# Separable sine-filter long convolutions around a Haar soft-threshold layer, four batches

A Trainium2 kernel in Tile, and a series of changes to it. Each change is traced through the code, then its result is given.

Three sine-MLP filters are built in regions that `part` cuts from the tile `z`, and each is stored zero-padded in `pads` so that one strided DMA yields a Toeplitz operand. `convolutions` runs two separable convolution layers per channel, writes first-level Haar pairs to `keep`, and carries them on through the eight slices of `sd` into `coef`. `mixing` multiplies the coefficients by `wmix` on TensorE, scales and soft-thresholds them and fills `z`; `inverse` undoes the Haar transform and runs the third layer, or parks a channel in `late` for `convolution`. All stages after the first two filters are registered with `at(tick, place, ...)` and called in sorted order of tick, place and registration, and that program order fixes every data dependency. Rotating tiles share small tags such as `res` (1 slot), `mid` and `co` (2), `y` (3) and `mm` (4 PSUM banks).

## The inputs

The reference program's inputs, by name, type and shape:

~~~text
x: float32 [4, 64, 256, 256]
L0_conv_z: float32 [1, 256, 33]
L0_conv_Xw1: float32 [33, 64]
L0_conv_Xb1: float32 [64]
L0_conv_Xw2: float32 [64, 64]
L0_conv_Xb2: float32 [64]
L0_conv_Xw3: float32 [64, 64]
L0_conv_Xb3: float32 [64]
L0_conv_Xwo: float32 [64, 64]
L0_conv_Xfreq: float32 [1, 64]
L0_conv_Yw1: float32 [33, 64]
L0_conv_Yb1: float32 [64]
L0_conv_Yw2: float32 [64, 64]
L0_conv_Yb2: float32 [64]
L0_conv_Yw3: float32 [64, 64]
L0_conv_Yb3: float32 [64]
L0_conv_Ywo: float32 [64, 64]
L0_conv_Yfreq: float32 [1, 64]
L0_conv_bias: float32 [64]
L1_conv_z: float32 [1, 256, 33]
L1_conv_Xw1: float32 [33, 64]
L1_conv_Xb1: float32 [64]
L1_conv_Xw2: float32 [64, 64]
L1_conv_Xb2: float32 [64]
L1_conv_Xw3: float32 [64, 64]
L1_conv_Xb3: float32 [64]
L1_conv_Xwo: float32 [64, 64]
L1_conv_Xfreq: float32 [1, 64]
L1_conv_Yw1: float32 [33, 64]
L1_conv_Yb1: float32 [64]
L1_conv_Yw2: float32 [64, 64]
L1_conv_Yb2: float32 [64]
L1_conv_Yw3: float32 [64, 64]
L1_conv_Yb3: float32 [64]
L1_conv_Ywo: float32 [64, 64]
L1_conv_Yfreq: float32 [1, 64]
L1_conv_bias: float32 [64]
L2_conv_v: float32 [2, 1, 1, 256, 256]
L2_conv_conv_w: float32 [2, 64, 64]
L2_conv_tau: float32 [2, 1, 1, 256, 256]
L3_conv_z: float32 [1, 256, 33]
L3_conv_Xw1: float32 [33, 64]
L3_conv_Xb1: float32 [64]
L3_conv_Xw2: float32 [64, 64]
L3_conv_Xb2: float32 [64]
L3_conv_Xw3: float32 [64, 64]
L3_conv_Xb3: float32 [64]
L3_conv_Xwo: float32 [64, 64]
L3_conv_Xfreq: float32 [1, 64]
L3_conv_Yw1: float32 [33, 64]
L3_conv_Yb1: float32 [64]
L3_conv_Yw2: float32 [64, 64]
L3_conv_Yb2: float32 [64]
L3_conv_Yw3: float32 [64, 64]
L3_conv_Yb3: float32 [64]
L3_conv_Ywo: float32 [64, 64]
L3_conv_Yfreq: float32 [1, 64]
L3_conv_bias: float32 [64]
~~~

## The kernel

This version passes the check below.

~~~python
import math
import numpy as np
import concourse.bass as bass
import concourse.tile as tile
from concourse import mybir
from concourse._compat import with_exitstack
F32 = mybir.dt.float32
F32R = mybir.dt.float32r
AF = mybir.ActivationFunctionType
ALU = mybir.AluOpType
PSUM = bass.MemoryType.PSUM
DRAM = bass.MemoryType.DRAM
B, C, S, EMB, ORD = 4, 64, 256, 33, 64
P = 128
ROW = S + P
GT = 4
EARLY = 4
BUFS = {"res": 1, "y": 3, "co": 2}
INV_2PI = float(np.float32(1.0 / (2.0 * math.pi)))
MAGIC = float(1.5 * 2.0**23)
C1 = 6.28125
C2 = 2028.0 / 2.0**20
C3 = float(np.float32(2.0 * math.pi - C1 - C2))
PI_IN = float(np.nextafter(np.float32(math.pi), np.float32(0)))
def ap(t, offset, dims):
    return bass.AP(tensor=t.tensor, offset=t.offset + offset, ap=dims)
@with_exitstack
def conv_seq_kernel(ctx, tc, x, fz, fw, bias, decay, haar, haar_row, factors, vt, taut, wmix, out):
    nc = tc.nc
    const = ctx.enter_context(tc.tile_pool(name="const", bufs=1))
    dram = ctx.enter_context(tc.tile_pool(name="dram", bufs=1, space=DRAM))
    zpool = ctx.enter_context(tc.tile_pool(name="zpool", bufs=1))
    tp = ctx.enter_context(tc.tile_pool(name="toep", bufs=5))
    io = ctx.enter_context(tc.tile_pool(name="io", bufs=2))
    mx = ctx.enter_context(tc.tile_pool(name="mx", bufs=2))
    psm = ctx.enter_context(tc.tile_pool(name="psm", bufs=4, space=PSUM))
    psx = ctx.enter_context(tc.tile_pool(name="psx", bufs=2, space=PSUM))
    hb = const.tile([P, P], F32R, name="hb")
    hbr = const.tile([P, P], F32R, name="hbr")
    hrow = const.tile([P, 2, P], F32, name="hrow")
    hsinv, ident = hrow[:, 0, :], hrow[:, 1, :]
    wb = const.tile([P, 2, P], F32, name="wb")
    bsb = const.tile([P, 3, C], F32, name="bsb")
    z = zpool.tile([P, 2, S, C], F32, name="z")
    sd = zpool.tile([P, 8, 2, 2, P], F32, name="sd")
    keep = [dram.tile([C, P, 2, 2, P], F32, name=f"keep{b}") for b in range(B)]
    coef = [dram.tile([2, C, P, S], F32, name=f"coef{b}") for b in range(B)]
    scales = dram.tile([S // 4 // GT, P, 2, GT, 16], F32, name="scales")
    pads = [dram.tile([C, 2, ROW], F32, name=f"pad{layer}") for layer in range(3)]
    late = dram.tile([B, C, P, 2, S], F32, name="late")
    room = z.rearrange("p h r c -> p (h r c)")
    free = [0]
    def part(n, parts=P):
        free[0] += n
        return room[:parts, free[0] - n : free[0]]
    dsb = part(S + 1)
    def filters(layer, queue):
        fz_sb, fw_sb = part(S + P, EMB), part(3 * P + 4)
        par = 3 * P
        st = {}
        def load():
            nc.sync.dma_start(fz_sb, fz[layer])
            queue.dma_start(fw_sb, fw[layer])
        def begin(n):
            ps = bank(f"fp{layer}_{n}").rearrange("p m s -> p (m s)")[:, :S]
            if n == 0:
                nc.tensor.matmul(ps, fz_sb[:, S:], fz_sb[:, :S], start=True, stop=True)
            else:
                nc.tensor.matmul(ps, fw_sb[:, (n - 1) * P : n * P], st["h"], start=True, stop=True)
            u, k = st["u"], st["k"] = part(S), part(S)
            nc.vector.tensor_scalar(
                u, ps, fw_sb[:, par + n : par + n + 1], fw_sb[:, par + 3 : par + 4], ALU.add, ALU.mult
            )
            nc.vector.tensor_scalar(k, u, INV_2PI, MAGIC, ALU.mult, ALU.add)
            nc.vector.tensor_scalar(k, k, -MAGIC, None, ALU.add)
        def finish(n):
            u, k, h = st["u"], st["k"], part(S)
            for c in (C1, C2, C3):
                nc.vector.scalar_tensor_tensor(u, k, -c, u, ALU.mult, ALU.add)
            nc.vector.tensor_scalar(u, u, PI_IN, -PI_IN, ALU.min, ALU.max)
            nc.scalar.activation(h, u, AF.Sin)
            st["h"] = h
        def end():
            ps = bank(f"fo{layer}").rearrange("p m s -> p (m s)")[:, :S]
            nc.tensor.matmul(ps, fw_sb[:, 2 * P : 3 * P], st["h"], start=True, stop=True)
            f = part(ROW)
            nc.vector.memset(f[:, S:], 0.0)
            nc.vector.scalar_tensor_tensor(f[:, :S], ps, dsb[:, S:], dsb[:, :S], ALU.mult, ALU.mult)
            for axis, queue in enumerate((nc.scalar, nc.sync)):
                queue.dma_start(pads[layer][:, axis, :], f[axis * C : (axis + 1) * C])
            st["f"] = f
        def warm(n):
            ps = psx.tile([P, 2, S], F32, name=f"warm{layer}", tag="mix")
            for i in range(n):
                nc.tensor.matmul(ps[:, i % 2, :], st["f"][:, :P], st["f"][:, :S], start=True, stop=True)
        steps = [(lambda n=n, do=do: do(n)) for n in range(3) for do in (begin, finish)]
        return [load, *steps, end, warm]
    def constants():
        signs, hbt = part(P), part(P)
        nc.sync.dma_start(hbt, haar[0])
        nc.sync.dma_start(signs, haar[1])
        nc.sync.dma_start(hrow, haar_row)
        nc.vector.memset(wb, 0.0)
        for r in range(2):
            nc.sync.dma_start(wb[r * C : (r + 1) * C, r, :], wmix)
        nc.scalar.copy(hb, signs)
        nc.scalar.copy(hbr, hbt)
    def tables():
        free[0] = S + 1
        vts, fac = (part(2 * 16 * S // 4).rearrange("p (i g k) -> p i g k", i=2, k=16) for _ in range(2))
        def load():
            nc.sync.dma_start(vts[:, 0], vt)
            nc.sync.dma_start(vts[:, 1], taut)
            nc.sync.dma_start(fac, factors)
        def scale(i):
            nc.vector.tensor_mul(vts[:, i], vts[:, i], fac[:, i])
            nc.sync.dma_start(
                scales[:, :, i].rearrange("n p g j -> p n (g j)"), vts[:, i].rearrange("p (n g) j -> p n (g j)", g=GT)
            )
        return [load, lambda: scale(0), lambda: scale(1)]
    def toeplitz(layer, c, name):
        t = tp.tile([P, 2, S], F32, name=name, tag="toep")
        nc.sync.dma_start(t, ap(pads[layer], c * 2 * ROW, [[1, P], [ROW, 2], [1, S]]))
        return t
    def bank(name):
        return psm.tile([P, 2, S], F32, name=name, tag="mm")
    def contract(ps, src, t):
        for m in range(2):
            nc.tensor.matmul(ps[:, m, :], src[:, 0, m * P : (m + 1) * P], t[:, ::-1], start=True, stop=False)
            nc.tensor.matmul(ps[:, m, P:], src[:, 1, m * P : (m + 1) * P], t[:, : P - 1 : -1], start=False, stop=True)
    def first(b, st, key, layer, new):
        def run(c):
            s = st[c]
            ps = bank(f"p{new}_{b}_{c}")
            contract(ps, s[key], s[layer][:, 0, :])
            a = io.tile([P, 2, S], F32, name=f"{new}_{b}_{c}", tag="mid")
            nc.scalar.copy(a, ps)
            s[new] = a
        return run
    def second(b, st, key, layer, res, new, tag, ahead=None):
        def run(c):
            s = st[c]
            if ahead is not None:
                s[ahead] = toeplitz(ahead, c, f"t{ahead}_{b}_{c}")
            ps = bank(f"p{new}_{b}_{c}")
            contract(ps, s[key], s[layer][:, 1, :])
            y = io.tile([P, 2, S], F32, name=f"{new}_{b}_{c}", tag=tag, bufs=BUFS[tag])
            nc.vector.scalar_tensor_tensor(y, s[res], bsb[:, layer, c : c + 1], ps, ALU.mult, ALU.add)
            s[new] = y
        return run
    def butterfly(b):
        d = mx.tile([P, 2, C], F32, name=f"bfly_{b}", tag="mag")
        nc.vector.tensor_sub(d, z[:, :, 0, :], z[:, :, 1, :])
        nc.vector.tensor_add(z[:, :, 0, :], z[:, :, 0, :], z[:, :, 1, :])
        nc.vector.tensor_copy(z[:, :, 1, :], d)
    events = []
    def at(tick, place, run, unit):
        events.append((tick, place, len(events), run, unit))
    def stream(stages, ticks):
        for unit, tick in enumerate(ticks):
            for s, stage in enumerate(stages):
                if stage is not None:
                    at(tick + s, -s, stage, unit)
    def convolutions(b, ticks, borders=()):
        st = {}
        def after(tick, n):
            for border in borders:
                left = sum(t < border + 2 for t in ticks) // 4
                if left - 2 <= n < left and tick >= border:
                    return border + 3 * (tick - border)
            return tick
        def load(c):
            xt = io.tile([P, 2, S], F32, name=f"x_{b}_{c}", tag="in", bufs=3)
            nc.sync.dma_start(xt, x[b, c].rearrange("(k p) w -> p k w", p=P))
            st[c] = {"x": xt, 0: toeplitz(0, c, f"t0_{b}_{c}")}
        last_second = second(b, st, "a1", 1, "y0", "y1", "res")
        def pairs(c):
            last_second(c)
            v = st.pop(c)["y1"].rearrange("p k (w e) -> p k w e", e=2)
            t = sd[:, c % 8]
            nc.vector.tensor_add(t[:, :, 0, :], v[:, :, :, 0], v[:, :, :, 1])
            nc.vector.tensor_sub(t[:, :, 1, :], v[:, :, :, 0], v[:, :, :, 1])
            nc.scalar.dma_start(keep[b][c], t)
        def levels(steps):
            def run(n):
                t = sd[:, n % 2 * 4 : n % 2 * 4 + 4]
                for step in steps:
                    v = t[:, :, :, 0, :].rearrange("p c k (w e) -> p (c k) w e", e=2 * step)
                    even, odd = v[:, :, :, 0], v[:, :, :, step]
                    nc.vector.tensor_sub(odd, even, odd)
                    nc.vector.scalar_tensor_tensor(even, even, 2.0, odd, ALU.mult, ALU.subtract)
            return run
        parts = {}
        def split(c):
            w = parts[c] = mx.tile([P, 2, 2, S], F32R, name=f"sp_{b}_{c}", tag="sp", bufs=1)
            t = sd[:, c % 8].rearrange("p k e w -> p k (e w)")
            nc.scalar.copy(w[:, 0], t)
            nc.vector.tensor_tensor(w[:, 1], t, w[:, 0].bitcast(F32), ALU.subtract)
        def down(c):
            ps = bank(f"pz_{b}_{c}")
            flat = "p k w -> p (k w)"
            for i in range(2):
                nc.tensor.matmul(ps.rearrange(flat), hbr, parts[c][:, i].rearrange(flat), start=(i == 0), stop=(i == 1))
            t = io.tile([P, 2, S], F32, name=f"co_{b}_{c}", tag="co", bufs=BUFS["co"])
            nc.scalar.copy(t, ps)
            nc.sync.dma_start(coef[b][:, c].rearrange("k p w -> p k w"), t)
        stream(
            [load, first(b, st, "x", 0, "a0"), second(b, st, "a0", 0, "x", "y0", "y", ahead=1), first(b, st, "y0", 1, "a1"), pairs],
            ticks,
        )
        for n in range(C // 4):
            end = ticks[4 * n + 3] + 4
            for s, steps in enumerate([(1,), (2, 4), (8, 16, 32, 64)]):
                at(after(end + 1 + s, n), 1, levels(steps), n)
            for j in range(4):
                at(after(end + 3 + j, n), 2, split, 4 * n + j)
                at(after(end + 4 + j, n), 2, down, 4 * n + j)
        return after(ticks[-1] + 11, C // 4 - 1)
    def mixing(b, start, n_act):
        st = {}
        def load(g):
            f = mx.tile([P, 2, S], F32, name=f"f_{b}_{g}", tag="f", bufs=3)
            nc.sync.dma_start(f, coef[b].rearrange("k c p w -> (k c) p w")[:, 2 * g : 2 * g + 2])
            st[g] = {"f": f}
            if g % GT == 0:
                t = mx.tile([P, 2, GT, 16], F32, name=f"vt_{b}_{g}", tag="vt")
                nc.sync.dma_start(t, scales[g // GT])
                st["vt", g // GT] = t
        def scale(g, i):
            return st["vt", g // GT][:, i, g % GT, :]
        def over(g, i, n):
            return scale(g, i)[:, :n].unsqueeze(2).to_broadcast([P, n, C])
        def mix(g):
            f = st[g]["f"]
            ps = psx.tile([P, 2, 2, S], F32, name=f"px_{b}_{g}", tag="mix")
            for q in range(2):
                for h in range(2):
                    nc.tensor.matmul(
                        ps[:, h, q, :],
                        f[:, q, h * P : (h + 1) * P],
                        wb.rearrange("p r n -> p (r n)"),
                        start=True,
                        stop=True,
                    )
            if g == 0:
                one, two = ps[:, :, 0, :P], ps[:, :, 0, P:]
                d = mx.tile([P, 2, P], F32, name=f"d_{b}", tag="mag")
                nc.vector.tensor_copy(d, two)
                nc.vector.tensor_sub(two, one, d)
                nc.vector.tensor_add(one, one, d)
            f4 = mx.tile([P, 16, C], F32, name=f"f4_{b}_{g}", tag="f4")
            px = ps.rearrange("p h q (r i o) -> p (h q r i) o", r=2, i=2)
            n = 16 - n_act
            nc.vector.tensor_tensor(f4[:, :n], px[:, :n], over(g, 0, n), ALU.mult)
            for j in range(n, 16):
                nc.scalar.mul(f4[:, j], px[:, j], scale(g, 0)[:, j : j + 1])
            st[g]["f4"] = f4
        def shrink(g):
            f4 = st[g]["f4"]
            mag = mx.tile([P, 16, C], F32, name=f"mag_{b}_{g}", tag="mag")
            nc.scalar.activation(mag, f4, AF.Abs)
            nc.scalar.activation(f4, f4, AF.Sign)
            nc.vector.tensor_sub(mag, mag, over(g, 1, 16))
            st[g]["mag"] = mag
        def signed(g):
            mag = st[g]["mag"]
            nc.vector.scalar_tensor_tensor(mag, mag, 0.0, st[g]["f4"], ALU.max, ALU.mult)
        def add(g):
            parts = st.pop(g)["mag"].rearrange("p (h r i) o -> p h r i o", h=2, i=2)
            nc.vector.tensor_add(z[:, :, 4 * g : 4 * g + 4, :], parts[:, :, :, 0, :], parts[:, :, :, 1, :])
        for g in range(S // 4):
            at(start + g - 2, 0, load, g)
            for s, stage in enumerate([mix, shrink, signed, add]):
                at(start + g + s, -1 - s, stage, g)
    def inverse(b, start, put_off):
        st = {}
        def fetch(c):
            if c == 0:
                butterfly(b)
            r = mx.tile([P, 2, 2, P], F32, name=f"r_{b}_{c}", tag="f", bufs=3)
            nc.sync.dma_start(r, keep[b][c])
            a = mx.tile([P, 2, 2, P], F32, name=f"zc_{b}_{c}", tag="mag")
            nc.scalar.copy(a, z[:, :, :, c].rearrange("p h (i k) -> p h k i", k=2))
            st[c] = {"r": r, "z": a}
        def rows(c):
            a = st[c]["z"]
            ps = psm.tile([P, 2, 2, P], F32, name=f"pw_{b}_{c}", tag="mm")
            for m in range(2):
                nc.tensor.matmul(ps[:, m, 0, :], a[:, 0, m, :], hsinv, start=True, stop=True)
                nc.tensor.transpose(ps[:, m, 1, :], a[:, 1, m, :], ident)
            w = mx.tile([P, 2, 2, 2, P], F32R, name=f"w_{b}_{c}", tag="f4")
            nc.scalar.copy(w[:, 0], ps)
            nc.vector.tensor_tensor(w[:, 1], ps, w[:, 0].bitcast(F32), ALU.subtract)
            st[c]["w"] = w
            if c not in put_off:
                st[c][2] = toeplitz(2, c, f"t2_{b}_{c}")
        def cols(c):
            ps = psm.tile([P, 2, 2, P], F32, name=f"pu_{b}_{c}", tag="mm")
            flat = "p m e w -> p (m e w)"
            for i in range(2):
                nc.tensor.matmul(
                    ps.rearrange(flat), hb, st[c]["w"][:, i].rearrange(flat), start=(i == 0), stop=(i == 1)
                )
            t = io.tile([P, 2, 2, P], F32, name=f"t_{b}_{c}", tag="res", bufs=BUFS["res"])
            nc.vector.scalar_tensor_tensor(t, st[c]["r"], 0.5, ps, ALU.mult, ALU.add)
            u = io.tile([P, 2, S], F32, name=f"u_{b}_{c}", tag="y", bufs=BUFS["y"])
            v = u.rearrange("p m (w e) -> p m w e", e=2)
            nc.vector.tensor_add(v[:, :, :, 0], t[:, :, 0, :], t[:, :, 1, :])
            nc.vector.tensor_sub(v[:, :, :, 1], t[:, :, 0, :], t[:, :, 1, :])
            st[c]["u"] = u
        ends = last(b, st, nc.scalar)
        for c in range(C):
            at(start + c, -1, fetch, c)
            at(start + c + 1, -9, rows, c)
            at(start + c + 2, -8, cols, c)
            if c in put_off:
                at(start + c + 3, -5, lambda c: nc.scalar.dma_start(late[b, c], st.pop(c)["u"]), c)
            else:
                for s, stage in enumerate(ends):
                    at(start + c + 3 + s, s - 7, stage, c)
    def last(b, st, queue):
        return [
            first(b, st, "u", 2, "a3"),
            second(b, st, "a3", 2, "u", "y3", "co"),
            lambda c: queue.dma_start(out[b, c].rearrange("(k p) w -> p k w", p=P), st.pop(c)["y3"]),
        ]
    def convolution(which, ticks, places):
        for (b, c), tick in zip(which, ticks):
            st = {}
            def load(c, b=b, st=st):
                u = io.tile([P, 2, S], F32, name=f"v_{b}_{c}", tag="in", bufs=3)
                nc.sync.dma_start(u, late[b, c])
                st[c] = {"u": u, 2: toeplitz(2, c, f"t2_{b}_{c}")}
            for s, (place, stage) in enumerate(zip(places, [load, *last(b, st, nc.sync)])):
                at(tick + s, place, stage, c)
    def spread(begin, end, n=C):
        return [begin + i * (end - begin - 1) // (n - 1) for i in range(n)]
    put_off = [[c for c in range(C) if c % 5 in (2, 4)]] * 2 + [range(2, C, 3), ()]
    deferred = [(b, c) for b in range(B) for c in put_off[b]]
    one, two, three = filters(0, nc.scalar), filters(1, nc.scalar), filters(2, nc.sync)
    one[0]()
    nc.sync.dma_start(dsb, decay)
    two[0]()
    nc.sync.dma_start(bsb, ap(bias, 0, [[0, P], [C, 3], [1, C]]))
    for do in (one[1], one[2], two[1], one[3], one[4], two[2], one[5], one[6], two[3], one[7], *two[4:7]):
        do()
    one[8](6)
    two[7]()
    two[8](9)
    for tick, do in enumerate([constants, None, None, *three[:-1], *tables()], 4):
        if do is not None:
            at(tick, 3, lambda unit, do=do: do(), 0)
    groups = S // 4
    ready = [convolutions(0, range(C))]
    begin = C
    start = ready[0] + 3
    ends, ahead = [], []
    for b in range(B):
        ends.append(start + groups + 3)
        mixing(b, start, 12 if b + 1 < B else 7)
        if b == 0:
            ahead = spread(begin, ends[0] + 2)
            ready.append(convolutions(1, ahead, borders=ends))
        elif b == 1:
            ahead = spread(begin, ends[1] + 2, C + EARLY)
            ready.append(convolutions(2, ahead[:C]))
            ahead = ahead[C:]
        elif b == 2:
            more = spread(begin, ends[2] + 2, C - EARLY)
            ready.append(convolutions(3, ahead + more, borders=ends[1:]))
            gaps = sorted(set(range(begin, ends[2] + 2)) - set(more))
            convolution(deferred[: len(gaps)], gaps, (0, -1, -2, -3))
            deferred = deferred[len(gaps) :]
        else:
            convolution(deferred, spread(start - 2, ends[3] + 2, len(deferred)), (0, -2, -1, -3))
        inverse(b, ends[b], put_off[b])
        if b + 1 < B:
            start = max(ends[b] + C, ready[b + 1] + 3)
            begin = start - 3
    for _, _, _, stage, unit in sorted(events, key=lambda e: e[:3]):
        stage(unit)
def _haar_order():
    down = np.zeros((P, 2), np.int64)
    for q in range(2):
        down[0, q] = q
        n = 1
        while n < P:
            down[n : 2 * n, q] = 2 * n + q * n + np.arange(n)
            n *= 2
    local = np.zeros(P, np.int64)
    n = 1
    while n < P:
        length = P // n
        local[length // 2 :: length] = n + np.arange(n)
        n *= 2
    along = np.concatenate([local, P + np.arange(P)])
    return down.reshape(-1), along, local
def _haar_local():
    h = np.zeros((P, P))
    h[0] = 1.0 / 16.0
    n = 1
    while n < P:
        length = P // n
        for i in range(n):
            h[n + i, i * length : i * length + length // 2] = length**-0.5
            h[n + i, i * length + length // 2 : (i + 1) * length] = -(length**-0.5)
        n *= 2
    return h.astype(np.float32)
def _decay():
    t = np.linspace(0.0, 1.0, S)
    deltas = np.linspace(math.log(0.01) / 1.5, math.log(0.01) / 0.3, C)
    d = np.exp(-t[None, :] * np.abs(deltas)[:, None]).astype(np.float32)[:, ::-1]
    scale = np.repeat(np.array([1.0 / (2 * S), 1.0], np.float32), C)
    return np.concatenate([np.tile(d, (2, 1)), scale[:, None]], axis=1)
def kernel(**inputs):
    import concourse.bacc as _bacc
    from concourse.bass_utils import run_bass_kernel_spmd as _run
    g = {k: np.asarray(v) for k, v in inputs.items()}
    def lay(a):
        return np.ascontiguousarray(a)
    layers = ("L0", "L1", "L3")
    fz, fw = [], []
    for n in layers:
        fz.append(np.concatenate([g[f"{n}_conv_z"][0, ::-1].T, g[f"{n}_conv_Xw1"], g[f"{n}_conv_Yw1"]], axis=1))
        w = np.zeros((2, ORD, 3 * P + 4), np.float32)
        for i, a in enumerate("XY"):
            for k, name in enumerate(("w2", "w3", "wo")):
                w[i, :, k * P + i * ORD : k * P + (i + 1) * ORD] = g[f"{n}_conv_{a}{name}"]
            for k, name in enumerate(("b1", "b2", "b3", "freq")):
                w[i, :, 3 * P + k] = g[f"{n}_conv_{a}{name}"].reshape(ORD)
        fw.append(w.reshape(P, 3 * P + 4))
    down, along, level = _haar_order()
    def coefficients(a):
        a = a.reshape(2, S, S)[:, down][:, :, along]
        return lay(a.reshape(2, S // 4, 4, 2, P).transpose(4, 1, 3, 2, 0).reshape(P, S // 4, 16))
    local = _haar_local()
    half = (local * np.where(np.arange(P) == 0, math.sqrt(2.0), 1.0)[:, None]).astype(np.float32)
    scaled = (half * np.float32(math.sqrt(0.5)))[level]
    rows = np.repeat(np.abs(local).max(axis=1), 2).reshape(1, S // 4, 1, 4, 1)
    signs = np.sign(local)
    factors = np.stack(
        [
            (rows**power * np.stack([first, np.full(P, second)], axis=1).reshape(P, 1, 2, 1, 1) * np.ones((1, 2))).reshape(
                P, S // 4, 16
            )
            for power, first, second in ((2, np.abs(scaled).max(axis=1), 0.5), (1, np.ones(P), math.sqrt(0.5)))
        ],
        axis=1,
    ).astype(np.float32)
    arrays = {
        "x": lay(g["x"]),
        "fz": lay(np.stack(fz)),
        "fw": lay(np.stack(fw)),
        "bias": lay(np.stack([g[f"{n}_conv_bias"] for n in layers])),
        "decay": _decay(),
        "haar": lay(np.stack([signs.T, signs])),
        "haar_row": lay(np.stack([scaled, np.eye(P, dtype=np.float32)], axis=1)),
        "factors": lay(factors),
        "vt": coefficients(g["L2_conv_v"]),
        "taut": coefficients(g["L2_conv_tau"]),
        "wmix": lay(g["L2_conv_conv_w"].transpose(2, 0, 1).reshape(C, 2 * C)),
    }
    nc = _bacc.Bacc("TRN2", target_bir_lowering=False, num_devices=1)
    args = [
        nc.dram_tensor(f"in_{n}", a.shape, mybir.dt.from_np(a.dtype), kind="ExternalInput").ap()
        for n, a in arrays.items()
    ]
    args.append(nc.dram_tensor("out_y", (B, C, S, S), F32, kind="ExternalOutput").ap())
    with tile.TileContext(nc) as tc:
        conv_seq_kernel(tc, *args)
    r = _run(nc, [{f"in_{n}": a for n, a in arrays.items()}], core_ids=[0])
    return r.results[0]["out_y"]
~~~

## The check

Each version is built for the chip and then run in the instruction-level simulator with its race detector on. The run must end, and the outputs must be finite and agree with the reference within bounds. A version can fail by a data race (a PSUM bank conflict among them), a semaphore race, a deadlock, NaN or inf, wrong values, a read of memory that it has not written, or a refusal by the build. The simulator fills memory that was never written with NaN and refuses most reads of bytes that still belong to an earlier tile. Tile gives a tile its slot at its first write; tiles of one tag take their slots in the order in which the code first writes them, while other ready work may be reordered; a deadlock over slots is found when the kernel is built.

## Change 1, to the kernel above

~~~diff
--- before.py
+++ after.py
@@ -14,7 +14,7 @@
 P = 128
 ROW = S + P
 GT = 4
-EARLY = 4
+EARLY = 8
 BUFS = {"res": 1, "y": 3, "co": 2}
 INV_2PI = float(np.float32(1.0 / (2.0 * math.pi)))
 MAGIC = float(1.5 * 2.0**23)
@@ -324,15 +324,15 @@
             second(b, st, "a3", 2, "u", "y3", "co"),
             lambda c: queue.dma_start(out[b, c].rearrange("(k p) w -> p k w", p=P), st.pop(c)["y3"]),
         ]
-    def convolution(which, ticks, places):
+    def convolution(which, ticks):
         for (b, c), tick in zip(which, ticks):
             st = {}
             def load(c, b=b, st=st):
                 u = io.tile([P, 2, S], F32, name=f"v_{b}_{c}", tag="in", bufs=3)
                 nc.sync.dma_start(u, late[b, c])
                 st[c] = {"u": u, 2: toeplitz(2, c, f"t2_{b}_{c}")}
-            for s, (place, stage) in enumerate(zip(places, [load, *last(b, st, nc.sync)])):
-                at(tick + s, place, stage, c)
+            for s, stage in enumerate([load, *last(b, st, nc.sync)]):
+                at(tick + s, -s, stage, c)
     def spread(begin, end, n=C):
         return [begin + i * (end - begin - 1) // (n - 1) for i in range(n)]
     put_off = [[c for c in range(C) if c % 5 in (2, 4)]] * 2 + [range(2, C, 3), ()]
@@ -358,22 +358,22 @@
     for b in range(B):
         ends.append(start + groups + 3)
         mixing(b, start, 12 if b + 1 < B else 7)
+        inverse(b, ends[b], put_off[b])
         if b == 0:
             ahead = spread(begin, ends[0] + 2)
             ready.append(convolutions(1, ahead, borders=ends))
         elif b == 1:
             ahead = spread(begin, ends[1] + 2, C + EARLY)
-            ready.append(convolutions(2, ahead[:C]))
+            ready.append(convolutions(2, ahead[:C], borders=ends))
             ahead = ahead[C:]
         elif b == 2:
             more = spread(begin, ends[2] + 2, C - EARLY)
             ready.append(convolutions(3, ahead + more, borders=ends[1:]))
-            gaps = sorted(set(range(begin, ends[2] + 2)) - set(more))
-            convolution(deferred[: len(gaps)], gaps, (0, -1, -2, -3))
-            deferred = deferred[len(gaps) :]
+            free = sorted(set(range(begin, ends[2] + 2)) - set(more))
+            convolution(deferred[: len(free)], free)
+            deferred = deferred[len(free) :]
         else:
-            convolution(deferred, spread(start - 2, ends[3] + 2, len(deferred)), (0, -2, -1, -3))
-        inverse(b, ends[b], put_off[b])
+            convolution(deferred, spread(start - 2, ends[3] + 2, len(deferred)))
         if b + 1 < B:
             start = max(ends[b] + C, ready[b + 1] + 3)
             begin = start - 3
~~~

The change raises `EARLY` to 8, registers `inverse` before the convolutions, passes `borders=ends` for `convolutions(2, ...)`, orders `convolution` stages by `-s`, and names the gap list `free`. Two things are to be checked: whether each slice of `sd` holds its channel until `split` has read it, and whether the regions of `room` that `part` hands to queued stages overlap no operand still to be read.

With `EARLY` 8, `ahead` is ticks 205 to 276: batch 2 takes 205–268, batch 3's first eight channels 269–276. Border 275 moves `split` of channels 61–63 to ticks 278, 281 and 284, while `pairs` of batch 3 rewrites slices 5–7 at 278, 279 and 280, place -4 before 2. Those channels are lost.

`free` becomes the gap list starting at 340, so the third filter's last `k` takes columns 2388–2643 of `room`, over the output weights of `fw_sb` at 2441–2568. Both faults spoil values, but slots are settled earlier, at build.

At tick 278 `cols(1)` of batch 1 writes `t` into the only `res` slot; its `u` then needs a `y` slot. The three are held by `y0` of batch 3's channels 5 and 6 and by `u` of channel 0. Each `y0` is freed by a `y1` queued in `res` behind that `t`, which only the new `u` frees. Channel 0's `u` is freed by `second` at tick 279, place -6, whose `mm` bank follows that of channel 1's `first`, place -7, which reads the missing `u`. Nothing moves.

Verdict: it deadlocks.

Result: the version deadlocked.

~~~text
DeadlockException: Deadlock detected!
Tile vt_2_8_18074 (needed by I-18075, InstDMACopy from kernel.py::227) is waiting for a slot of tag 'vt' of pool 'mx' (bufs=2); all of that tag's slots are held by vt_2_0_17538, vt_2_4_17824.
Tile x_3_10_17590 (needed by I-17591, InstDMACopy from kernel.py::174) is waiting for a slot of tag 'in' of pool 'io' (bufs=3); all of that tag's slots are held by x_3_7_15445, x_3_8_17495, x_3_9_17540.
Tile u_1_1_15517 (needed by I-15518, InstTensorTensor from kernel.py::308) is waiting for a slot of tag 'y' of pool 'io' (bufs=3); all of that tag's slots are held by u_1_0_15464, y0_3_5_15432, y0_3_6_15491.
Tile r_1_5_15654 (needed by I-15655, InstDMACopy from kernel.py::281) is waiting for a slot of tag 'f' of pool 'mx' (bufs=3); all of that tag's slots are held by r_1_2_15493, r_1_3_15553, r_1_4_15615.
[cut]
~~~

## Change 2, to the kernel above

~~~diff
--- before.py
+++ after.py
@@ -331,8 +331,8 @@
                 u = io.tile([P, 2, S], F32, name=f"v_{b}_{c}", tag="in", bufs=3)
                 nc.sync.dma_start(u, late[b, c])
                 st[c] = {"u": u, 2: toeplitz(2, c, f"t2_{b}_{c}")}
-            for s, (place, stage) in enumerate(zip(places, [load, *last(b, st, nc.sync)])):
-                at(tick + s, place, stage, c)
+            for s, stage in enumerate([load, *last(b, st, nc.sync)]):
+                at(tick + s, -s, stage, c)
     def spread(begin, end, n=C):
         return [begin + i * (end - begin - 1) // (n - 1) for i in range(n)]
     put_off = [[c for c in range(C) if c % 5 in (2, 4)]] * 2 + [range(2, C, 3), ()]
~~~

The change makes `convolution` ignore `places` and queue its four stages at place `-s`, so that in the last batch's window `second` precedes `first` within a tick. Two things are to be checked: whether each `second` follows the `first` that writes its own `a3`, and whether every tile of tags `mid` and `co` gets a slot without waiting on work queued behind it.

The gap call already passed `(0, -1, -2, -3)`, so only the last window moves. Its 59 channels start at distinct ticks from 468 to 538. A channel starting at T runs `first` at T+1 and `second` at T+2; the tick is compared before the place, so each `second` follows the `first` that wrote its `a3`.

Within one tick, `second` now reads the earlier channel's `a3` before `first` writes the next, so this stream keeps one `mid` tile. Batch 2's `inverse` still runs until tick 474. At tick 470 channel 60 and a deferred channel hold both `mid` slots while channel 61 needs one. The matmuls of channel 60's `second` free it; they need only a bank, and `rows`, `cols`, `first` and `second` take four of four in `mm`.

In `co`, `y3` of channel 60 and of a deferred channel fill both slots at tick 470. Channel 61's `y3` waits for an output DMA, which reads an already written tile and takes no slot. At tick 540 the new `inverse` adds one `a3` beside the last deferred one, again two.

Verdict: it passes the check.

Result: the version passed the check.

## Change 3, to the kernel above

~~~diff
--- before.py
+++ after.py
@@ -35,6 +35,7 @@
     mx = ctx.enter_context(tc.tile_pool(name="mx", bufs=2))
     psm = ctx.enter_context(tc.tile_pool(name="psm", bufs=4, space=PSUM))
     psx = ctx.enter_context(tc.tile_pool(name="psx", bufs=2, space=PSUM))
+    hbt = const.tile([P, P], F32, name="hbt")
     hb = const.tile([P, P], F32R, name="hb")
     hbr = const.tile([P, P], F32R, name="hbr")
     hrow = const.tile([P, 2, P], F32, name="hrow")
@@ -96,7 +97,7 @@
         steps = [(lambda n=n, do=do: do(n)) for n in range(3) for do in (begin, finish)]
         return [load, *steps, end, warm]
     def constants():
-        signs, hbt = part(P), part(P)
+        signs = part(P)
         nc.sync.dma_start(hbt, haar[0])
         nc.sync.dma_start(signs, haar[1])
         nc.sync.dma_start(hrow, haar_row)
~~~

The change makes `hbt` a tile of its own in the `const` pool instead of a region that `constants` takes from `room` through `part`. Two things are to be checked: whether all pools together still fit in a partition of SBUF, and whether the regions that `part` hands to the third filter at their new offsets overlap nothing still to be read.

Per partition, `const` held 3,840 bytes and gains 128 × 4 = 512. `z` takes 131,072, `sd` 16,384 and `toep` 5 × 2,048 = 10,240. `io` takes eleven slots of 2,048, or 22,528; `mx` takes 8,192 for `mag`, 8,192 for `f4`, 6,144 for `f`, 4,096 for `sp` and 1,024 for `vt`. The sum is 212,224. The Trainium skill's SBUF page gives 224 KiB less 16 KiB of DMA scratch, about 208 KiB, so all pools fit.

`tables()` runs before any event, sets `free[0] = S + 1` and takes columns 257–4352. At tick 4 `signs` takes 4353–4480, and the third filter's 2,688 columns follow at 4481–7168. Its `fz_sb` and `fw_sb` lie at 1801–2572 and `dsb` at 0–256, so none is touched while it is computed.

The tables do overlie `fz_sb` and `fw_sb`, but they load at tick 15, after `end` at tick 14 has read the last weights. Older filter regions under the new ones were read before tick 4 in program order, and dependencies on `z` hold each overwrite back.

Verdict: it passes the check.

Result: the version passed the check.

## Change 4, on top of change 2

~~~diff
--- before.py
+++ after.py
@@ -324,7 +324,7 @@
             second(b, st, "a3", 2, "u", "y3", "co"),
             lambda c: queue.dma_start(out[b, c].rearrange("(k p) w -> p k w", p=P), st.pop(c)["y3"]),
         ]
-    def convolution(which, ticks, places):
+    def convolution(which, ticks):
         for (b, c), tick in zip(which, ticks):
             st = {}
             def load(c, b=b, st=st):
@@ -358,22 +358,22 @@
     for b in range(B):
         ends.append(start + groups + 3)
         mixing(b, start, 12 if b + 1 < B else 7)
+        inverse(b, ends[b], put_off[b])
         if b == 0:
             ahead = spread(begin, ends[0] + 2)
             ready.append(convolutions(1, ahead, borders=ends))
         elif b == 1:
             ahead = spread(begin, ends[1] + 2, C + EARLY)
-            ready.append(convolutions(2, ahead[:C]))
+            ready.append(convolutions(2, ahead[:C], borders=ends))
             ahead = ahead[C:]
         elif b == 2:
             more = spread(begin, ends[2] + 2, C - EARLY)
             ready.append(convolutions(3, ahead + more, borders=ends[1:]))
-            gaps = sorted(set(range(begin, ends[2] + 2)) - set(more))
-            convolution(deferred[: len(gaps)], gaps, (0, -1, -2, -3))
-            deferred = deferred[len(gaps) :]
+            free = sorted(set(range(begin, ends[2] + 2)) - set(more))
+            convolution(deferred[: len(free)], free)
+            deferred = deferred[len(free) :]
         else:
-            convolution(deferred, spread(start - 2, ends[3] + 2, len(deferred)), (0, -2, -1, -3))
-        inverse(b, ends[b], put_off[b])
+            convolution(deferred, spread(start - 2, ends[3] + 2, len(deferred)))
         if b + 1 < B:
             start = max(ends[b] + C, ready[b + 1] + 3)
             begin = start - 3
~~~

The change drops the `places` parameter and arguments, registers `inverse` before the convolutions of each batch, passes `borders=ends` for `convolutions(2, ...)`, and names the gap list `free`. Two things are to be checked: whether the regions of `room` that `part` hands to queued stages overlap no operand still to be read, and whether each slice of `sd` holds its channel until `split` has read it.

`part` looks up `free` when it is called, and the queued stages call it after the loop has bound `free` to the gap ticks. `more` is 336 + i·71//59, so the first gap is 341. `constants` takes columns 341–596 of `room`; the third filter follows, and in `begin(2)` `u` takes 2133–2388 and `k` 2389–2644. Its `fw_sb` sits at 2185–2572 with the output weights at 2441–2568. `end` reads those columns two ticks later and multiplies by whole-turn counts, so `pads[2]` is wrong for every batch. This fault comes first, at tick 12, but it reaches the output only through the convolution term that `last` adds to `u` times its bias, and the printed code does not show how large that term is.

The second comes at tick 278. Batch 2's channel 59 loads at tick 267, so `split` of channels 56–59 was due at 274–277; with border 275, `after` gives 274, 275, 278 and 281. Batch 3's channels 2 and 3 load at 274 and 276, and their `pairs` write slices 2 and 3 at 278, place -4, and 280. `split` of channels 58 and 59 then reads batch 3's pairs, `coef[2]` takes them, and batch 2's output carries both faults.

Verdict: it gives wrong values.

Result: the version gave wrong values.

~~~text
output 0 (4, 64, 256, 256): relative error 2.521e-02 (under 2e-2 is asked for); farthest at (2, 59, 88, 166): 73.97241973876953 for 80.43923950195312
~~~

## Change 5, to the kernel above

~~~diff
--- before.py
+++ after.py
@@ -363,7 +363,7 @@
             ready.append(convolutions(1, ahead, borders=ends))
         elif b == 1:
             ahead = spread(begin, ends[1] + 2, C + EARLY)
-            ready.append(convolutions(2, ahead[:C]))
+            ready.append(convolutions(2, ahead[:C], borders=ends))
             ahead = ahead[C:]
         elif b == 2:
             more = spread(begin, ends[2] + 2, C - EARLY)
~~~

The change passes `borders=ends` to `convolutions(2, ...)`, so that `after` may move that batch's `levels`, `split` and `down` events to later ticks. Two things are to be checked: whether every `down` has written `coef[2]` before `load` in `mixing` reads it, and whether each slice of `sd` still holds batch 2's channel when its `split` reads it.

At this call `ends` is [144, 275]. No tick of batch 2 is below 146, so border 144 selects no group; all 64 are below 277, so border 275 selects groups 14 and 15 and triples their distance past 275. The last `down`, channel 63, moves from tick 282 to 275 + 3·7 = 296. `start` stays max(339, 299) = 339, and `load` in `mixing` begins at 337, so `coef[2]` is completely written before it is read.

Slices 0–3 of `sd` hold batch 2's channels 56–59. Channel 59 loads at tick 205 + 62 = 267, so `end` is 271 and the four `split` calls were due at 274, 275, 276 and 277. `after` now gives 274, 275, 278 and 281.

Batch 3's four early channels load at 272, 273, 274 and 276, and `pairs` writes slices 0–3 four ticks later: 276, 277, 278 and 280. Slices 0 and 1 are read in time. Slice 2 is rewritten at tick 278, place -4, before `split` at place 2, and slice 3 at 280 before 281. `coef[2]` receives batch 3's pairs for channels 58 and 59, which `mixing` spreads through batch 2.

Verdict: it gives wrong values.

Result: the version gave wrong values.

~~~text
output 0 (4, 64, 256, 256): relative error 2.517e-02 (under 2e-2 is asked for); farthest at (2, 59, 88, 166): 73.91157531738281 for 80.43923950195312
~~~
